# Expert phase: half-tile (rest) units finish their down projection one unit later instead of two, with the engine schedules realigned

A Trainium2 kernel in raw Bass, reviewed for correctness before it was run.

## The reference

~~~python
import numpy as np
import jax
import jax.numpy as jnp
def _softmax(x, axis=-1):
    return jax.nn.softmax(x, axis=axis)
def _gelu(x):
    return jax.nn.gelu(x, approximate=True)
def _silu(x):
    return jax.nn.silu(x)
def _sigmoid(x):
    return jax.nn.sigmoid(x)
def _layernorm(x, axis=-1, eps=1e-05):
    m = jnp.mean(x, axis=axis, keepdims=True)
    v = jnp.var(x, axis=axis, keepdims=True)
    return (x - m) / jnp.sqrt(v + eps)
def _scatter_add(tgt, idx, src, axis=0):
    return tgt.at[idx].add(src)
def _segment_sum(src, seg, n):
    return jax.ops.segment_sum(src, seg, n)
kernel_name = 'mk_adaln_d1_jaxref_r4_9c84b6'
def setup_inputs(seed: int=0):
    np.random.seed(seed)
    _w = jnp.asarray
    def _L0_attn_setup():
        import jax, jax.numpy as jnp
        import numpy as np
        ROPE_THETA = 10000.0
        def rope(t, rot_dim):
            S = t.shape[-2]
            half = rot_dim // 2
            inv_freq = 1.0 / ROPE_THETA ** (jnp.arange(0, rot_dim, 2, dtype=jnp.float32) / rot_dim)
            freqs = jnp.arange(S, dtype=jnp.float32)[:, None] * inv_freq[None, :]
            freqs = jnp.repeat(freqs, 2, axis=-1)
            cos, sin = (jnp.cos(freqs), jnp.sin(freqs))
            t_rot, t_pass = (t[..., :rot_dim], t[..., rot_dim:])
            x = t_rot.reshape(*t_rot.shape[:-1], half, 2)
            rh = jnp.stack([-x[..., 1], x[..., 0]], axis=-1).reshape(t_rot.shape)
            t_rot = t_rot * cos + rh * sin
            return jnp.concatenate([t_rot, t_pass], axis=-1)
        def feature_map(x):
            norm = jnp.sqrt(jnp.sum(x * x, axis=-1, keepdims=True))
            return x / jnp.maximum(norm, 1e-12)
        key = jax.random.key(seed)
        kx, kwi, kwo = jax.random.split(key, 3)
        B, S, D = (8, 1024, 512)
        scale = 0.02
        return {'X': jax.random.normal(kx, (B, S, D), dtype=jnp.float32), 'W_in': jax.random.normal(kwi, (3 * D, D), dtype=jnp.float32) * scale, 'b_in': jnp.zeros((3 * D,), dtype=jnp.float32), 'W_out': jax.random.normal(kwo, (D, D), dtype=jnp.float32) * scale, 'b_out': jnp.zeros((D,), dtype=jnp.float32)}
    _L0_attn_in = _L0_attn_setup()
    def _L0_ffn_setup():
        import jax, jax.numpy as jnp
        import numpy as np
        H = 512
        E = 64
        I = 128
        SI = 128
        TOP_K = 8
        B, T = (2, 128)
        key = jax.random.key(seed)
        ks = jax.random.split(key, 8)
        s = 0.02
        return {'h': jax.random.normal(ks[0], (B, T, H), jnp.float32), 'gate_w': jax.random.normal(ks[1], (E, H), jnp.float32) * s, 'gu_w': jax.random.normal(ks[2], (E, 2 * I, H), jnp.float32) * s, 'dp_w': jax.random.normal(ks[3], (E, H, I), jnp.float32) * s, 'sh_gate_w': jax.random.normal(ks[4], (SI, H), jnp.float32) * s, 'sh_up_w': jax.random.normal(ks[5], (SI, H), jnp.float32) * s, 'sh_down_w': jax.random.normal(ks[6], (H, SI), jnp.float32) * s, 'sh_gate1_w': jax.random.normal(ks[7], (1, H), jnp.float32) * s}
    _L0_ffn_in = _L0_ffn_setup()
    _L0_c = _w((lambda *s: np.random.randn(*s).astype(np.float32) * 0.05)(4, 512))
    _L0_wmod = _w((lambda *s: np.random.randn(*s).astype(np.float32) * 0.05)(512, 6 * 512) * 512 ** (-0.5))
    _d = {'L0_attn_X': _L0_attn_in['X'], 'L0_attn_W_in': _L0_attn_in['W_in'], 'L0_attn_b_in': _L0_attn_in['b_in'], 'L0_attn_W_out': _L0_attn_in['W_out'], 'L0_attn_b_out': _L0_attn_in['b_out'], 'L0_ffn_gate_w': _L0_ffn_in['gate_w'], 'L0_ffn_gu_w': _L0_ffn_in['gu_w'], 'L0_ffn_dp_w': _L0_ffn_in['dp_w'], 'L0_ffn_sh_gate_w': _L0_ffn_in['sh_gate_w'], 'L0_ffn_sh_up_w': _L0_ffn_in['sh_up_w'], 'L0_ffn_sh_down_w': _L0_ffn_in['sh_down_w'], 'L0_ffn_sh_gate1_w': _L0_ffn_in['sh_gate1_w'], 'L0_c': _L0_c, 'L0_wmod': _L0_wmod}
    _x0 = _d['L0_attn_X']
    _d['L0_attn_X'] = jax.random.normal(jax.random.fold_in(jax.random.key(seed), 1), (4, 512, 512), dtype=_x0.dtype)
    del _x0
    return _d
def reference(L0_attn_X, L0_attn_W_in, L0_attn_b_in, L0_attn_W_out, L0_attn_b_out, L0_ffn_gate_w, L0_ffn_gu_w, L0_ffn_dp_w, L0_ffn_sh_gate_w, L0_ffn_sh_up_w, L0_ffn_sh_down_w, L0_ffn_sh_gate1_w, L0_c, L0_wmod):
    def _L0_attn_ref(X, W_in, b_in, W_out, b_out):
        import jax, jax.numpy as jnp
        import numpy as np
        ROPE_THETA = 10000.0
        def rope(t, rot_dim):
            S = t.shape[-2]
            half = rot_dim // 2
            inv_freq = 1.0 / ROPE_THETA ** (jnp.arange(0, rot_dim, 2, dtype=jnp.float32) / rot_dim)
            freqs = jnp.arange(S, dtype=jnp.float32)[:, None] * inv_freq[None, :]
            freqs = jnp.repeat(freqs, 2, axis=-1)
            cos, sin = (jnp.cos(freqs), jnp.sin(freqs))
            t_rot, t_pass = (t[..., :rot_dim], t[..., rot_dim:])
            x = t_rot.reshape(*t_rot.shape[:-1], half, 2)
            rh = jnp.stack([-x[..., 1], x[..., 0]], axis=-1).reshape(t_rot.shape)
            t_rot = t_rot * cos + rh * sin
            return jnp.concatenate([t_rot, t_pass], axis=-1)
        def feature_map(x):
            norm = jnp.sqrt(jnp.sum(x * x, axis=-1, keepdims=True))
            return x / jnp.maximum(norm, 1e-12)
        D = X.shape[-1]
        QKV = jnp.einsum('bsd,ed->bse', X, W_in) + b_in
        Q, K, V = jnp.split(QKV, 3, axis=-1)
        rot_dim = D // 2
        Q = rope(Q, rot_dim)
        K = rope(K, rot_dim)
        A = jnp.sum(feature_map(K) * V, axis=-2)
        Y = A[:, None, :] * Q
        Y = jnp.einsum('bsd,ed->bse', Y, W_out) + b_out
        return Y + X
    def _L0_ffn_ref(h, gate_w, gu_w, dp_w, sh_gate_w, sh_up_w, sh_down_w, sh_gate1_w):
        import jax, jax.numpy as jnp
        import numpy as np
        H = 512
        E = 64
        I = 128
        SI = 128
        TOP_K = 8
        B, T = (2, 128)
        Bb, Tt, Hh = h.shape
        x = h.reshape(Bb * Tt, Hh)
        N = x.shape[0]
        logits = x @ gate_w.T
        topv, topi = jax.lax.top_k(logits, TOP_K)
        rw = jax.nn.softmax(topv.astype(jnp.float32), axis=-1).astype(x.dtype)
        W = jnp.zeros((N, E), x.dtype).at[jnp.arange(N)[:, None], topi].set(rw)
        gu = jnp.einsum('nh,eih->nei', x, gu_w)
        gate, up = (gu[..., :I], gu[..., I:])
        inter = jax.nn.silu(gate) * up
        inter_w = inter * W[:, :, None]
        out = jnp.einsum('nei,ehi->nh', inter_w, dp_w)
        sh_inter = jax.nn.silu(x @ sh_gate_w.T) * (x @ sh_up_w.T)
        sh_out = sh_inter @ sh_down_w.T
        sh_g = jax.nn.sigmoid(x @ sh_gate1_w.T)
        out = out + sh_g * sh_out
        return out.reshape(Bb, Tt, Hh)
    x = L0_attn_X
    mod = (_silu(L0_c) @ L0_wmod).reshape(L0_c.shape[0], 6, 1, -1)
    sa, ca, ga, sb, cb, gb = (mod[:, 0], mod[:, 1], mod[:, 2], mod[:, 3], mod[:, 4], mod[:, 5])
    ga = (2 * (ga >= 0) - 1) * jnp.maximum(jnp.abs(ga), 0.25)
    gb = (2 * (gb >= 0) - 1) * jnp.maximum(jnp.abs(gb), 0.25)
    h = _layernorm(x, axis=-1) * (1 + ca) + sa
    x = x + ga * _L0_attn_ref(h, L0_attn_W_in, L0_attn_b_in, L0_attn_W_out, L0_attn_b_out)
    h = _layernorm(x, axis=-1) * (1 + cb) + sb
    x = x + gb * _L0_ffn_ref(h, L0_ffn_gate_w, L0_ffn_gu_w, L0_ffn_dp_w, L0_ffn_sh_gate_w, L0_ffn_sh_up_w, L0_ffn_sh_down_w, L0_ffn_sh_gate1_w)
    return x
_drawn_inputs = setup_inputs
def setup_inputs(seed=0):
    import zlib
    import numpy as np
    out = dict(_drawn_inputs(seed))
    spreads = {'L0_attn_b_in': (0.0, 0.312), 'L0_attn_b_out': (0.0, 0.35)}
    factors = {'L0_ffn_gate_w': 8.0,
     'L0_ffn_gu_w': 8.0,
     'L0_ffn_dp_w': 8.0,
     'L0_ffn_sh_gate_w': 8.0,
     'L0_ffn_sh_up_w': 8.0,
     'L0_ffn_sh_down_w': 8.0,
     'L0_ffn_sh_gate1_w': 8.0}
    for name, (base, spread) in spreads.items():
        noise = np.random.default_rng([zlib.crc32(name.encode()), seed]).standard_normal(out[name].shape)
        drawn = base * np.exp(spread * noise) if base else spread * noise
        out[name] = jnp.asarray(drawn.astype(out[name].dtype))
    for name, factor in factors.items():
        out[name] = (out[name] * factor).astype(out[name].dtype)
    return out
~~~

## The kernel before

This version passed the check below.

Parts that the change does not touch are left out, as marked.

~~~python
from contextlib import ExitStack
import numpy as np
import concourse.bass as bass
from concourse import mybir
ALU = mybir.AluOpType
ACT = mybir.ActivationFunctionType
F32 = mybir.dt.float32
BF16 = mybir.dt.bfloat16
I32 = mybir.dt.int32
U32 = mybir.dt.uint32
P = 128
BATCH = 4
SEQ = 512
D = 512
KC = D // P
TPB = SEQ // P
TOKENS = BATCH * SEQ
TILES = TOKENS // P
ROT = D // 2
HALF = ROT // 2
EXPERTS = 64
TOPK = 8
INNER = 128
EV = EXPERTS + 1
GU = 2 * INNER
WROW = KC * GU + D
WSLOTS = 4
SLOT_COLS = TOKENS // P
PAIRS = TOKENS * TOPK
XW = D + EXPERTS
ROUND = 8
YBUFS = 4
RING = 4
PAIR = 2 * 128
TURN_AHEAD = 2
STORE_BACK = 2
FIXED = 2
HALF_TILE = P // 2
HALVES = range(2)
REST = 18
REST_HALVES = 2 * REST
LISTED = 8
FIRST_LISTED = EXPERTS - LISTED + 1
LAP_EXPERTS = ROUND // FIXED
LAPS = (LISTED + TOKENS * TOPK // (FIXED * P) + LAP_EXPERTS - 1) // LAP_EXPERTS
LIST = ROUND * (LAPS + 1)
OWN_LAPS = LISTED // LAP_EXPERTS
EVX = EV + LISTED
COUNT_AT, CUM_AT, ROWS_AT, REST_AT, LIST_AT = 1, 2, 3, 4, 5
REST_AFTER = [22 + 2 * (42 * m // 17) for m in range(REST)]
BODY = []
for n in range(FIXED * (FIRST_LISTED - 1)):
    BODY.append((1 + n // FIXED, n % FIXED))
    if n + 1 in REST_AFTER:
        BODY.append((None, REST_AFTER.index(n + 1)))
BODY_TILES = len(BODY)
REST_TILE = [t for t in range(BODY_TILES) if BODY[t][0] is None]
UNIT = []
for t in range(BODY_TILES):
    if BODY[t][0] is None:
        UNIT.append((t,))
    elif BODY[t][1] == 0:
        UNIT.append((t, t + 1))
BODY_UNITS = len(UNIT)
for q in range(LAP_EXPERTS + 1):
    UNIT.append((BODY_TILES + FIXED * q, BODY_TILES + FIXED * q + 1))
REST_UNIT = [u for u in range(BODY_UNITS) if len(UNIT[u]) == 1]
assert len(REST_TILE) == REST and REST_UNIT[-1] < BODY_UNITS - 2 and BODY_UNITS % 2 == 0 and sorted(t for u in UNIT[:BODY_UNITS] for t in u) == list(range(BODY_TILES))
SWAPPED = EV * SLOT_COLS
DUMMY_COL = 2 * SWAPPED
BACK = 5
SOON = 2
FIRST_SUMS = 12
EARLY = 2
LATE = TOPK - EARLY
BY_PE = 4
NMOD = 6
LN_EPS = 1e-5
NEG = -3.0e38
ROOT_GUESS = 1.8348545e-20
C_ID, C_TRI, C_TRIX, C_FLAT = 0, 128, 256, 256 + EVX
C_DUMMY = C_FLAT + LIST
C_STEP = C_DUMMY + REST_HALVES
C_NEXT = C_STEP + 1
CONSTS = C_NEXT + 1
PICKS = [(7, 6, 5), (4, 3), (2, 1), (0,)]
PARTS = [(1, 4), (4, 6), (6, 8), (8, 12), (12, 38), (38, EXPERTS + 1)]
LAST_PARTS = (4, 5)
PART_OF_EXPERT = {e: i for i, (a, b) in enumerate(PARTS) for e in range(a, b)}
# ... lines 90 to 96 left out
def build(nc, x_in, w_in, b_col, b_row, w_out, b_out, gates, experts, c_t, w_mod, tables, rope_rows,
          rope_cols, out):
    slots = nc.dram_tensor("slot_table", [P * EXPERTS * SLOT_COLS, 1], I32)
    h2_rows = nc.dram_tensor("h2_rows", [TOKENS, XW], F32)
    y_rows = nc.dram_tensor("y_rows", [PAIRS, D], F32)
    h2t_kept = nc.dram_tensor("h2t_kept", [P, KC * SEQ], F32)
    mod_rows = nc.dram_tensor("mod_rows", [BATCH, NMOD * D], F32)
    ctx = ExitStack()
    with ctx:
        def sb(name, shape, dt=F32):
            return ctx.enter_context(nc.sbuf_tensor(name, shape, dt))
        def sem(name):
            return ctx.enter_context(nc.semaphore(name))
# ... lines 110 to 240 left out
        bank = [ctx.enter_context(nc.psum_tensor(f"bank{i}", [P, 512], F32)) for i in range(8)]
        sum_bank = [bank[i] for i in (0, 1, 2, 3, 6)]
        QUAD = P // TPB
# ... lines 244 to 338 left out
        s_rest_gu = sem("s_rest_gu")
        s_rest_down = sem("s_rest_down")
        s_xg = [sem(f"s_xg{i}") for i in range(ROUND)]
        s_gid = sem("s_gid")
# ... lines 343 to 374 left out
        FIRST_TURN = (3, 5, 6, 7)
        LAST = BATCH - 1
        KEPT, HELD = 1, 2
# ... lines 378 to 382 left out
        HT = TPB // 2
# ... lines 384 to 402 left out
        def _(sp):
# ... lines 404 to 473 left out
            def load_listed(u, q):
                e = sp.value_load(plan[1][:, bass.ds(u * FIXED, 1)], min_val=1, max_val=EXPERTS)
                sp.dma_start(fixed_w[q], experts[bass.ds(e, 1)].rearrange("o p w -> (o p) w")).then_inc(s_ws[q], 16)
            def rest_expert(n, h):
                return sp.value_load(rest[0:1, 1, 2 * n + h:2 * n + h + 1], min_val=1, max_val=EXPERTS)
            def load_rest_gu(n):
                for h in HALVES:
                    e = rest_expert(n, h)
                    sp.dma_start(rest_w[h][:, 0:KC * GU], experts[bass.ds(e, 1), :, 0:KC * GU].rearrange("o p w -> (o p) w")).then_inc(s_rest_gu, 16)
            def load_rest_down(n):
                for h in HALVES:
                    e = rest_expert(n, h)
                    sp.dma_start(rest_w[h][:, KC * GU:WROW], experts[bass.ds(e, 1), :, KC * GU:WROW].rearrange("o p w -> (o p) w")).then_inc(s_rest_down, 16)
            by_lane = slots[:, :].rearrange("(p c) w -> p (c w)", p=P)
            def load_table(i):
                a, b = PARTS[i]
                sp.dma_start(tbl[:, a * SLOT_COLS:b * SLOT_COLS], by_lane[:, (a - 1) * SLOT_COLS:(b - 1) * SLOT_COLS]).then_inc(s_tbl[min(i, LAST_PARTS[0])], 16)
            def picks_in(i):
                sp.wait_ge(s_scat_last[i], 16 * TPB * len(PICKS[i]))
            load_fixed(1)
            sp.wait_ge(s_scat[0], 16 * TOPK * TPB * 2)
            sp.wait_ge(s_scat[1], 16 * TOPK * TPB)
            picks_in(0)
            load_table(0)
            load_fixed(2)
            sp.wait_ge(s_ws[1], 16)
            load_fixed(3)
            picks_in(1)
            load_table(1)
            load_fixed(4)
            def next_fixed(e):
                sp.wait_ge(s_d, FIXED * e)
                load_fixed(e + WSLOTS)
            picks_in(2)
            load_table(2)
            next_fixed(1)
            picks_in(3)
            for i in range(3, len(PARTS)):
                load_table(i)
            for h in HALVES:
                sp.dma_start(tbl[rows_of(1 - h), SWAPPED + SLOT_COLS:2 * SWAPPED], by_lane[rows_of(h), :]).then_inc(s_swapped, 16)
            next_fixed(2)
            next_fixed(3)
            assert REST_UNIT[0] > 4
            sp.wait_ge(s_shd, TILES)
            sp.wait_ge(s_rest, 2)
            load_rest_gu(0)
            load_rest_down(0)
            def next_rest_gu(u):
                n = REST_UNIT.index(u) + 1
                sp.wait_ge(s_G, u + 1)
                if n < REST:
                    load_rest_gu(n)
            def after_down(t):
                e, n = BODY[t]
                sp.wait_ge(s_d, t + 1)
                if e is None:
                    if n + 1 < REST:
                        load_rest_down(n + 1)
                elif e + WSLOTS < FIRST_LISTED:
                    load_fixed(e + WSLOTS)
                else:
                    sp.wait_ge(s_plan, 2)
                    load_listed(e + WSLOTS - FIRST_LISTED, (e - 1) % WSLOTS)
            for u in range(BODY_UNITS + 1):
                if u in REST_UNIT:
                    next_rest_gu(u)
                if u - 2 in REST_UNIT:
                    after_down(UNIT[u - 2][0])
                if u > 3 and u - 1 not in REST_UNIT:
                    after_down(UNIT[u - 1][1])
            def slot_free(r, q):
                sp.wait_ge(s_d, listed_tile(r, FIXED * (q + 1)))
                apart(sp)
            used = laps_used(sp)
            last = used - 1
            with sp.If(used > OWN_LAPS):
                with sp.Fori(1, LAPS) as r:
                    with sp.If(r < last):
                        for q in range(LAP_EXPERTS):
                            slot_free(r - 1, q)
                            load_listed(r * LAP_EXPERTS + q, q)
            listed_at = sp.value_load(size[0:1, 1:2], min_val=0, max_val=FIXED * LAPS * LAP_EXPERTS)
            def all_landed(e):
                tiles = listed_at + (BODY_TILES + FIXED * (e + 1 - FIRST_LISTED))
                for j, landed in enumerate(s_sc):
                    sp.wait_ge(landed, ((tiles + (YBUFS - 1 - j)) >> (YBUFS.bit_length() - 1)) * 16)
                    apart(sp)
            def read_early(k, groups):
                all_landed(EXPERTS - (TOPK - 1 - k))
                for g in groups:
                    sp.dma_start(early[k][g], y_view[g, :, TOPK - 1 - k, :]).then_inc(s_early[k], 16)
            def read_back(g, h):
                sp.dma_start(back_half[g % BACK][h], y_view[g, :, h * LATE // 2:(h + 1) * LATE // 2, :]).then_inc(s_fl[g % BACK][h], 16)
            for q in range(LAP_EXPERTS):
                slot_free(last - 1, q)
                load_listed(last * LAP_EXPERTS + q, q)
                if q >= 1:
                    read_early((q - 1) // 2, range(TILES // 2 * ((q - 1) % 2), TILES // 2 * ((q - 1) % 2 + 1)))
            read_early(1, range(TILES // 2, TILES))
            all_landed(EXPERTS - LATE // 2)
            for g in range(2):
                read_back(g, 1)
            for g in range(2, BACK):
                slot_free(last, g - 2)
                read_back(g, 1)
            def refill_second(g):
                sp.wait_ge(s_row3, g - BACK + 1)
                if g >= 2 * BACK:
                    sp.wait_ge(s_pre, g - 2 * BACK + 1)
                read_back(g, 1)
            for q in range(WSLOTS):
                sp.wait_ge(s_ws[q], used * 16 + (FIRST_LISTED - 1) // WSLOTS * 16)
                apart(sp)
            for j, landed in enumerate(s_sc):
                sp.wait_ge(landed, used * (16 * ROUND // YBUFS) + 16 * ((BODY_TILES + YBUFS - 1 - j) // YBUFS))
                apart(sp)
            for g in range(BACK):
                read_back(g, 0)
                refill_second(BACK + g)
            for g in range(TILES):
                if g + BACK < TILES:
                    sp.wait_ge(s_ft, g + 1)
                    read_back(g + BACK, 0)
                sp.wait_ge(s_fo, g + 1)
                sp.dma_start(out_view[:, g:g + 1, :], x_tiles[:, g:g + 1, :]).then_inc(s_out, 16)
                if 2 * BACK <= g + 2 * BACK - 1 < TILES:
                    refill_second(g + 2 * BACK - 1)
            sp.wait_ge(s_out, 16 * TILES)
        @block.gpsimd
        def _(pool):
            pool.iota(tbl[:, :], pattern=[[0, DUMMY_COL + 1]], base=PAIRS, channel_multiplier=0).then_inc(s_fill, 1)
            pool.iota(pair[:, :, :], pattern=[[P * TOPK, TILES], [1, TOPK]], base=0, channel_multiplier=TOPK).then_inc(s_fill, 1)
            pool.iota(first_row[:, :], pattern=[[TOKENS, EXPERTS]], base=0, channel_multiplier=0).then_inc(s_fill, 1)
            def put_pair(b, i, k, done):
                pool.indirect_dma_start(
                    out=slots[:, :], out_offset=bass.IndirectOffsetOnAxis(ap=place[b % 2][:, i, k:k + 1], axis=0),
                    in_=pair[:, b * TPB + i, k:k + 1], in_offset=None).then_inc(done, 16)
# ... lines 612 to 680 left out
            def put_body(t):
                e, n = BODY[t]
                if t >= BODY_TILES - STORE_BACK:
                    put_listed(0, t - BODY_TILES)
                elif e is None:
                    put_rows(t, t, sid_rest[:, n:n + 1])
                else:
# ... lines 688 to 733 left out
        def _(sc):
# ... lines 735 to 753 left out
            def key_norms(b, tiles=range(TPB)):
                for i in tiles:
                    sc.wait_ge(s_kro, TPB * b + i + 1)
                    if i == 0 and b:
                        sc.wait_ge(s_rn, b)
                    if i == 0 and b == 2:
                        sc.wait_ge(s_shi, 1)
                    if i or b:
# ... lines 762 to 779 left out
            def turned_h2(b, part=range(KC)):
                if b == HELD:
                    sc.wait_ge(s_kept, 16)
                elif b:
                    sc.wait_ge(s_shg, b)
                else:
# ... lines 786 to 856 left out
            def take_x(u, r):
                for i, n in enumerate(UNIT[u]):
                    sc.wait_ge(s_T, tile_count(n, r) + 1)
                    if u >= 2:
# ... lines 861 to 863 left out
            def silu(u, r):
                sc.wait_ge(s_G, unit_count(u, r) + 1)
                if u >= 2:
                    sc.wait_ge(s_in, unit_count(u, r) - 1)
                if u in REST_UNIT:
                    sc.activation(act[u % 2][:, 0:INNER], rest_bank[:, 0:INNER], ACT.Silu).then_inc(s_sl, 1)
                else:
# ... lines 871 to 907 left out
            for u in range(BODY_UNITS):
                take_x(u + 1, 0)
                for t in UNIT[u]:
                    own_body(t)
                silu(u, 0)
# ... lines 913 to 928 left out
        def _(ve):
# ... lines 930 to 1010 left out
            VA = TPB * 6 + 11
            VQ = 4 + 1
            def keys_values(b, tiles=range(TPB), between=None):
                for i in tiles:
# ... lines 1015 to 1032 left out
                    ve.nop().then_inc(s_kvr, 1)
                    if i == 0 and b:
                        ve.wait_ge(s_as, b)
                    ve.tensor_tensor(kv[:, i, :], kb, vb, ALU.mult).then_inc(s_kvp, 1)
# ... lines 1037 to 1076 left out
            VD = 5 + TPB
# ... lines 1078 to 1114 left out
            VB = 3 * TPB + 12
# ... lines 1116 to 1181 left out
            VC = 3 + 3 * TPB
# ... lines 1183 to 1347 left out
            def rest_rows():
                t0.mark(ve.scalar_tensor_tensor(out=rest_f[:, 0, :], in0=plan_bank[0:1, 0:REST_HALVES], scalar=float(2 * FIXED),
                                                in1=const[0:1, C_FLAT:C_FLAT + REST_HALVES], op0=ALU.add, op1=ALU.add))
                t0.mark(ve.tensor_scalar(rest_f[:, 1, :], plan_bank[0:1, 40:40 + REST_HALVES], float(EXPERTS), None, ALU.min))
                t0.mark(ve.tensor_copy(cum_listed[:, :], plan_bank[0:EVX, 81:82]))
                t0.mark(ve.tensor_scalar(size_f[:, 0:1], plan_bank[0:1, 80:81], float(ROUND - 1), None, ALU.add))
                step(t0, ve.tensor_scalar(size_f[:, 1:2], plan_bank[0:1, 80:81], -float(FIXED * LISTED), None, ALU.add))
                ve.nop().then_inc(s_rest, 1)
            def rest_lists():
                t0.mark(ve.tensor_scalar(rest_f[:, 2, :], rest_f[:, 0, :], float(2 * SWAPPED), 5000.0, ALU.is_ge, ALU.mult))
                t0.mark(ve.tensor_copy(rest[:, 1, :], rest_f[:, 1, :]))
                t0.mark(ve.tensor_copy(rest_i[:, 1, :], const[0:1, C_FLAT:C_FLAT + REST_HALVES]))
                step(t0, ve.tensor_copy(size[:, :], size_f[:, :]))
                t0.mark(ve.tensor_scalar(size[:, 0:1], size[:, 0:1], ROUND.bit_length() - 1, None, ALU.logical_shift_right))
                step(t0, ve.tensor_tensor(rest_f[:, 0, :], rest_f[:, 0, :], rest_f[:, 2, :], ALU.add))
                step(t0, ve.tensor_tensor(rest_f[:, 0, :], rest_f[:, 0, :], const[0:1, C_DUMMY:C_DUMMY + REST_HALVES], ALU.min))
                step(t0, ve.tensor_copy(rest_i[:, 0, :], rest_f[:, 0, :]))
                step(t0, ve.tensor_tensor(rest_i[:, 1, :], rest_i[:, 1, :], rest_i[:, 0, :], ALU.bitwise_xor))
                t0.mark(ve.tensor_scalar(rest_i[:, 0, :], rest_i[:, 0, :], 1, None, ALU.logical_shift_right))
                step(t0, ve.tensor_scalar(rest_i[:, 1, :], rest_i[:, 1, :], 1, None, ALU.bitwise_and))
                t0.mark(ve.tensor_copy(rest_f[:, 0, :], rest_i[:, 0, :]))
                step(t0, ve.tensor_copy(rest_f[:, 1, :], rest_i[:, 1, :]))
                step(t0, ve.scalar_tensor_tensor(out=rest_f[:, 0, :], in0=rest_f[:, 1, :], scalar=float(SWAPPED), in1=rest_f[:, 0, :],
                                                 op0=ALU.mult, op1=ALU.add))
                ve.tensor_copy(rest[:, 0, :], rest_f[:, 0, :]).then_inc(s_rest, 1)
            def mark_past():
                ve.tensor_scalar(past_listed[:, :], const[0:EVX, C_FLAT:C_FLAT + LIST], cum_listed[:, 0:1], None,
                                 ALU.is_ge).then_inc(s_past, 1)
            def gated(u, r):
                ve.wait_ge(s_sl, unit_count(u, r) + 1)
                if u >= RING:
                    ve.wait_ge(s_d, tile_count(UNIT[u - RING][-1], r) + 1)
                if isinstance(r, int) and r == 0:
                    if u == COUNT_AT:
                        take_over()
                    if u == CUM_AT:
                        take_cum()
                    if u == ROWS_AT:
                        rest_rows()
                    if u == LIST_AT:
                        take_listed()
                if u in REST_UNIT:
                    ve.tensor_tensor(inter[u % RING][:, 0:INNER], rest_bank[:, INNER:GU], act[u % 2][:, 0:INNER], ALU.mult).then_inc(s_in, 1)
                else:
                    ve.tensor_tensor(inter[u % RING], pair_bank[u % 2][:, PAIR:2 * PAIR], act[u % 2], ALU.mult).then_inc(s_in, 1)
                if isinstance(r, int) and r == 0:
                    if u == COUNT_AT:
                        count_over()
                    if u == CUM_AT:
                        cumulate()
                    if u == ROWS_AT:
                        mark_past()
                    if u == REST_AT:
                        rest_lists()
                    if u == LIST_AT:
                        plan_listed()
            def take_y(n, r):
                t = tile_count(n, r)
                ve.wait_ge(s_d, t + 1)
                ve.wait_ge(s_wgt, t + 1)
                if n >= YBUFS:
                    ve.wait_ge(s_sc[n % YBUFS], 16 * (n // YBUFS) + r * (16 * ROUND // YBUFS))
                ve.tensor_scalar(yb[n % YBUFS], bank[4 + n % 2][:, :], wgt[:, n % ROUND:n % ROUND + 1], None, ALU.mult).then_inc(s_y, 1)
            def take_inter(u):
                ve.wait_ge(s_I, REST_UNIT.index(u) + 1)
                ve.tensor_copy(inter[u % RING][:, P:2 * P], rest_bank[:, GU:GU + P]).then_inc(s_iT, 1)
            def taken(u, r):
                for b in [u - 2] * (u - 2 in REST_UNIT) + [u - 1] * (u >= 1 and u - 1 not in REST_UNIT):
                    for n in UNIT[b]:
                        take_y(n, r)
            def lists(t):
                if t == 6:
                    list_fixed(2)
                if t == 10:
                    list_fixed(3)
                if t == 12:
                    for i in LAST_PARTS:
                        list_fixed(i)
                if t == 14:
                    list_rest(0)
                if t + 10 in REST_TILE[1:]:
                    list_rest(REST_TILE.index(t + 10))
                if t + ROUND >= BODY_TILES:
                    list_listed(0, t + ROUND - BODY_TILES)
            assert REST_TILE[0] > 16 and REST_TILE[1] > 24
            for u in range(BODY_UNITS):
                for t in UNIT[u]:
                    lists(t)
                if u - 1 in REST_UNIT:
                    take_inter(u - 1)
                gated(u, 0)
                taken(u, 0)
            def lap(r):
                for q in range(LAP_EXPERTS):
                    u = BODY_UNITS + q
                    for j in range(FIXED * q, FIXED * q + FIXED):
                        list_listed(r, j + ROUND)
                    gated(u, r)
                    taken(u, r)
            used = laps_used(ve)
            for r in range(OWN_LAPS):
                lap(r)
            with ve.If(used > OWN_LAPS):
                with ve.Fori(OWN_LAPS, LAPS) as r:
                    with ve.If(r < used):
                        lap(r)
            taken(BODY_UNITS, used)
            tf = Tally(s_fm)
            def late_pair(g):
                part = back[g % BACK]
                ve.wait_ge(s_fl[g % BACK][1], 16 * (g // BACK + 1))
                step(tf, ve.tensor_tensor(part[4], part[4], part[5], ALU.add))
                ve.tensor_tensor(early[0][g], early[0][g], part[4], ALU.add).then_inc(s_pre, 1)
            paired = {}
            def early_pair(g):
                paired[g] = tf.mark(ve.tensor_tensor(early[0][g], early[0][g], early[1][g], ALU.add))
            for k in range(EARLY):
                ve.wait_ge(s_early[k], 16 * TILES)
            for g in range(FIRST_SUMS):
                early_pair(g)
            for g in range(TILES):
                if g + FIRST_SUMS < TILES:
                    early_pair(g + FIRST_SUMS)
                ve.wait_ge(s_fm, paired[g])
                if g >= BACK:
                    ve.wait_ge(s_pre, g - BACK + 1)
                ve.wait_ge(s_ft, g + 1)
                step(tf, ve.tensor_tensor(early[0][g], early[0][g], sum_bank[g % BACK][:, :], ALU.add))
                step(tf, ve.tensor_tensor(early[0][g], early[0][g], rows_g[:, g // TPB, :], ALU.mult))
                ve.tensor_tensor(x_at(g), x_at(g), early[0][g], ALU.add).then_inc(s_fo, 1)
                if g + BACK < TILES:
                    ve.wait_ge(s_fm, paired[g + BACK])
                    late_pair(g + BACK)
        @block.tensor
        def _(pe):
            pe.wait_ge(s_silu, 1)
            def modulate(m, chunks=range(KC)):
                for k in chunks:
                    if m == 0:
                        pe.wait_ge(s_wmod_part[k], 16)
                    elif k == 0:
                        pe.wait_ge(s_wmod[m], 16)
                    mm = pe.matmul(mod_bank[m], silu_c[:, k * BATCH:(k + 1) * BATCH], wmod[m][:, k, :],
# ... lines 1491 to 1522 left out
            def turn_h(b, part=range(KC)):
                for c in part:
                    if c < 2 and b >= 2:
                        pe.wait_ge(s_h2T, KC * (b - 1))
                    if c < 2 and b:
                        pe.wait_ge(s_hT, KC * b)
                    if c >= 2:
# ... lines 1530 to 1535 left out
            def keys_values(b, *groups):
                if b:
                    pe.wait_ge(s_hT, KC * (b + 1))
                for i, j in groups or [(i, j) for i in range(TPB) for j in range(2)]:
                    if i or b:
                        pe.wait_ge(s_kvr, 2 * TPB * b + 2 * (i - 1) + j + 1)
                    if i == 0 and b >= 2:
                        pe.wait_ge(s_sht, TPB - 1 + j)
                    for k in range(KC):
                        if b == 0 and i == 0:
                            pe.wait_ge(s_hT, k + 1)
                        mm = pe.matmul(bank[2 + j][:, :], hT[:, k, i * P:(i + 1) * P],
                                       win[:, k, (j + 1) * D:(j + 2) * D], start=(k == 0), stop=(k == KC - 1))
                    mm.then_inc(s_kv, 1)
            def queries(b, part=range(KC)):
                for c in part:
                    if c < 2 and b:
                        pe.wait_ge(s_or, TPB * b)
                    if c >= 2:
# ... lines 1555 to 1650 left out
            def shared_down(b, tiles=range(TPB)):
                pe.wait_ge(s_shi, b + 1)
                pe.wait_ge(s_dw, b + 1)
                for i in tiles:
                    if b == 0 and i >= 2:
                        pe.wait_ge(s_sht, i - 1)
                    if b == KEPT and i == 2:
                        pe.wait_ge(s_rd, BATCH)
                    if b == HELD and i >= 2:
                        pe.wait_ge(s_sht, TPB * KEPT + i - 1)
                    if b == LAST and i >= 2:
                        pe.wait_ge(s_sht, TPB * HELD + i - 1)
                    if b == LAST and i < 2:
                        pe.wait_ge(s_sht, TPB * KEPT + i + 3)
                    pe.matmul(bank[down_banks[b][i]][:, :], inter_of[b][:, i * P:(i + 1) * P], down_w[b],
# ... lines 1666 to 1696 left out
            for b in range(BATCH):
                for i in range(TPB):
                    project(b, i)
                    if i == 0 and b + 1 < BATCH:
                        turn_h(b + 1, range(2, KC))
                    if b == 1:
# ... lines 1703 to 1737 left out
            def turn(u, r):
                for n in UNIT[u]:
                    t = tile_count(n, r)
                    pe.wait_ge(s_xg[n % ROUND], 16 * (n // ROUND + 1) + r * 16)
                    if n >= 2:
                        pe.wait_ge(s_xT, t - 1)
                    for k in range(KC):
                        mm = pe.transpose(bank[n % 2][:, k * P:(k + 1) * P], xg[n % ROUND][:, k * P:(k + 1) * P], ident)
                    mm.then_inc(s_T, 1)
            def gate_up(u, r, w):
                if u >= 2:
                    pe.wait_ge(s_in, unit_count(u, r) - 1)
                pe.wait_ge(s_xT, tile_count(UNIT[u][-1], r) + 1)
                for j in range(2):
                    for k in range(KC):
                        at = k * GU + j * INNER
                        mm = pe.matmul(pair_bank[u % 2][:, j * PAIR:(j + 1) * PAIR], w[:, at:at + INNER], xT[u % 2][:, k, :],
                                       start=(k == 0), stop=(k == KC - 1))
                mm.then_inc(s_G, 1)
            def gate_up_rest(u):
                n = REST_UNIT.index(u)
                if n:
                    pe.wait_ge(s_iT, n)
                pe.wait_ge(s_xT, UNIT[u][0] + 1)
                for k in range(KC):
                    for h in HALVES:
                        mm = pe.matmul(rest_bank[rows_of(h), 0:GU], xT[u % 2][:, k, rows_of(h)], rest_w[h][:, k * GU:(k + 1) * GU],
                                       start=(k == 0), stop=(k == KC - 1), tile_position=(0, h * HALF_TILE))
                mm.then_inc(s_G, 1)
            def down(u, r, w):
                pe.wait_ge(s_in, unit_count(u, r) + 1)
                for i, n in enumerate(UNIT[u]):
                    if n >= 2:
                        pe.wait_ge(s_y, tile_count(n, r) - 1)
                    pe.matmul(bank[4 + n % 2][:, :], inter[u % RING][:, i * P:(i + 1) * P], w[:, KC * GU:WROW],
                              start=True, stop=True).then_inc(s_d, 1)
            def down_rest(u):
                n = UNIT[u][0]
                pe.wait_ge(s_iT, REST_UNIT.index(u) + 1)
                pe.wait_ge(s_y, n - 1)
                for h in HALVES:
                    mm = pe.matmul(bank[4 + n % 2][rows_of(h), :], inter[u % RING][:, P + h * HALF_TILE:P + (h + 1) * HALF_TILE],
                                   rest_w[h][:, KC * GU:WROW], start=True, stop=True, tile_position=(0, h * HALF_TILE))
                mm.then_inc(s_d, 1)
            def turn_inter(u):
                pe.wait_ge(s_in, u + 1)
                pe.transpose(rest_bank[:, GU:GU + P], inter[u % RING][:, 0:INNER], ident).then_inc(s_I, 1)
            def flat_rest(to):
                pe.matmul(to[0:1, 0:REST_HALVES], half_step[:, :], past_halves[:, :], start=True, stop=True)
                pe.matmul(to[0:1, 40:40 + REST_HALVES], ones1[0:EV, :], past_halves[:, :], start=True, stop=True)
                pe.matmul(to[0:1, 80:81], listed[:, :], ones1[0:EVX, :], start=True, stop=True)
                pe.matmul(to[0:EVX, 81:82], const[0:EVX, C_TRIX:C_TRIX + EVX], listed[:, :], start=True, stop=True)
            def plan_step(u):
                if u == COUNT_AT:
                    pe.wait_ge(s_rd, BATCH)
                    pe.matmul(plan_bank[0:EV, 0:1], seen[:, TPB, :], ones_bf[:, 0:1], start=True, stop=True)
                if u == CUM_AT:
                    pe.wait_ge(s_past, 1)
                    pe.matmul(plan_bank[0:EV, 0:1], const[0:EV, C_TRIX:C_TRIX + EV], over_halves[:, :], start=True, stop=True)
                if u == ROWS_AT:
                    pe.wait_ge(s_past, 2)
                    flat_rest(plan_bank)
                if u == LIST_AT:
                    pe.wait_ge(s_past, 3)
                    pe.matmul(plan_bank[0:1, 0:LIST], list_step[:, :], past_listed[:, :], start=True, stop=True)
                    pe.matmul(plan_bank[0:1, LIST:2 * LIST], const[0:EVX, C_NEXT:C_NEXT + 1], past_listed[:, :], start=True, stop=True)
            def slot_of(u):
                return fixed_w[(u - BODY_UNITS if u >= BODY_UNITS else BODY[UNIT[u][0]][0] - 1) % WSLOTS]
            def downs(u, r):
                if u - 2 in REST_UNIT:
                    n = REST_UNIT.index(u - 2)
                    pe.wait_ge(s_rest_down, 32 * (n + 1))
                    down_rest(u - 2)
                if u >= 1 and u - 1 not in REST_UNIT:
                    down(u - 1, r, slot_of(u - 1))
            def body(u):
                turn(u + 1, 0)
                if u == 0:
                    pe.wait_ge(s_sht, TPB * (HELD + 1))
                if u == 1:
                    pe.wait_ge(s_sht, TILES)
                plan_step(u)
                if u in REST_UNIT:
                    pe.wait_ge(s_rest_gu, 32 * (REST_UNIT.index(u) + 1))
                    gate_up_rest(u)
                else:
                    e = BODY[UNIT[u][0]][0]
                    pe.wait_ge(s_ws[(e - 1) % WSLOTS], 16 * ((e - 1) // WSLOTS + 1))
                    gate_up(u, 0, slot_of(u))
                if u - 1 in REST_UNIT:
                    turn_inter(u - 1)
                downs(u, 0)
            def lap(r):
                for q in range(LAP_EXPERTS):
                    u = BODY_UNITS + q
                    turn(u + 1, r)
                    pe.wait_ge(s_ws[q], r * 16 + 16 * ((FIRST_LISTED - 1) // WSLOTS + 1))
                    gate_up(u, r, fixed_w[q])
                    downs(u, r)
            pe.wait_ge(s_shi, BATCH)
            turn(0, 0)
            for u in range(BODY_UNITS):
                body(u)
            used = laps_used(pe)
            for r in range(OWN_LAPS):
                lap(r)
            with pe.If(used > OWN_LAPS):
                with pe.Fori(OWN_LAPS, LAPS) as r:
                    with pe.If(r < used):
                        lap(r)
            end = listed_tile(used, 0)
            downs(BODY_UNITS, used)
            def late_row(g, k):
                pe.wait_ge(s_fl[g % BACK][k // (LATE // 2)], 16 * (g // BACK + 1))
                return pe.matmul(sum_bank[g % BACK][:, :], ident, back[g % BACK][k], start=(k == BY_PE - 1), stop=(k == BY_PE - 2))
            pe.wait_ge(s_xT, end + TURN_AHEAD)
            apart(pe)
            for g in range(BACK):
                for k in range(BY_PE - 1, LATE):
                    mm = late_row(g, k)
                mm.then_inc(s_row3, 1)
            for g in range(TILES):
                for k in range(BY_PE - 2):
                    late_row(g, k)
                late_row(g, BY_PE - 2).then_inc(s_ft, 1)
                n = g + BACK - 1
                if BACK <= n < TILES:
                    pe.wait_ge(s_fo, n - BACK + 1)
                    late_row(n, BY_PE - 1).then_inc(s_row3, 1)
def _constants():
    c = np.zeros((P, CONSTS), np.float32)
    c[:, C_ID:C_ID + P] = np.eye(P)
    c[:, C_TRI:C_TRI + P] = np.triu(np.ones((P, P)), 1)
    c[:EVX, C_TRIX:C_TRIX + EVX] = np.triu(np.ones((EVX, EVX)))
    c[:, C_FLAT:C_FLAT + LIST] = np.arange(LIST)
    c[:, C_DUMMY:C_DUMMY + REST_HALVES] = 2 * DUMMY_COL + np.arange(REST_HALVES) % 2
    c[:EV, C_STEP] = SLOT_COLS
    c[EXPERTS, C_STEP] = FIRST_LISTED * SLOT_COLS - (EXPERTS * SLOT_COLS + FIXED)
    c[EV:EVX, C_STEP] = SLOT_COLS
    c[EVX - 1, C_STEP] = 1e5
    c[:EVX, C_NEXT] = 1
    c[EXPERTS, C_NEXT] = FIRST_LISTED - EXPERTS
    inv = (1.0 / np.float32(10000.0) ** (np.arange(0, ROT, 2, dtype=np.float32) / np.float32(ROT))).astype(np.float32)
    freqs = np.arange(SEQ, dtype=np.float32)[:, None] * inv[None, :]
    cos = np.cos(freqs.astype(np.float64)).astype(np.float32)
    sin = np.sin(freqs.astype(np.float64)).astype(np.float32)
    by_row = lambda a: np.ascontiguousarray(a.reshape(TPB, P, ROT).transpose(1, 0, 2))
    rows = np.stack([by_row(np.concatenate([cos, cos], 1)), by_row(np.concatenate([-sin, sin], 1))])
    cols = np.ascontiguousarray(np.stack([cos.T, sin.T]))
    return c, rows, cols
def _layout(i):
    g = {n: np.asarray(a) for n, a in i.items()}
    order = np.concatenate([np.arange(0, ROT, 2), np.arange(1, ROT, 2), np.arange(ROT, D)])
    qkv = np.concatenate([order, D + order, 2 * D + order])
    chunks = lambda a: np.ascontiguousarray(a.reshape(KC, P, -1).transpose(1, 0, 2))
    w_in = chunks(g["L0_attn_W_in"][qkv].T)
    b_in = g["L0_attn_b_in"][qkv]
    w_out = chunks(g["L0_attn_W_out"].T[order])
# ... lines 1896 to 1909 left out
def kernel(**inputs):
# ... lines 1911 to 1914 left out
    for name, a in _layout(inputs).items():
        arrays[f"in_{name}"] = a
        args.append(nc.dram_tensor(f"in_{name}", a.shape, mybir.dt.from_np(a.dtype), kind="ExternalInput").ap())
    out = nc.dram_tensor("out_dram", (TOKENS, D), F32, kind="ExternalOutput").ap()
# ... lines 1919 to 1922 left out
~~~

## The change

Each rest unit packs 64 rows of two experts into one tile and needs an extra transpose of its gated activations before the down projection. The change gives these units the same cadence as ordinary pairs: the transpose is issued at the start of the next unit, ahead of that unit's gate and up matmuls, and the down projection follows them. The vector engine then takes the rest tile's result one unit earlier, and the sync engine reloads the rest down weights one unit earlier. The special cases for `u - 2` disappear from all three schedules.

~~~diff
--- before.py
+++ after.py
@@ -537,12 +537,10 @@
                     load_listed(e + WSLOTS - FIRST_LISTED, (e - 1) % WSLOTS)
             for u in range(BODY_UNITS + 1):
                 if u in REST_UNIT:
                     next_rest_gu(u)
-                if u - 2 in REST_UNIT:
-                    after_down(UNIT[u - 2][0])
-                if u > 3 and u - 1 not in REST_UNIT:
-                    after_down(UNIT[u - 1][1])
+                if u > 3:
+                    after_down(UNIT[u - 1][-1])
             def slot_free(r, q):
                 sp.wait_ge(s_d, listed_tile(r, FIXED * (q + 1)))
                 apart(sp)
             used = laps_used(sp)
@@ -1411,10 +1409,10 @@
             def take_inter(u):
                 ve.wait_ge(s_I, REST_UNIT.index(u) + 1)
                 ve.tensor_copy(inter[u % RING][:, P:2 * P], rest_bank[:, GU:GU + P]).then_inc(s_iT, 1)
             def taken(u, r):
-                for b in [u - 2] * (u - 2 in REST_UNIT) + [u - 1] * (u >= 1 and u - 1 not in REST_UNIT):
-                    for n in UNIT[b]:
+                if u:
+                    for n in UNIT[u - 1]:
                         take_y(n, r)
             def lists(t):
                 if t == 6:
                     list_fixed(2)
@@ -1803,16 +1801,17 @@
                     pe.matmul(plan_bank[0:1, LIST:2 * LIST], const[0:EVX, C_NEXT:C_NEXT + 1], past_listed[:, :], start=True, stop=True)
             def slot_of(u):
                 return fixed_w[(u - BODY_UNITS if u >= BODY_UNITS else BODY[UNIT[u][0]][0] - 1) % WSLOTS]
             def downs(u, r):
-                if u - 2 in REST_UNIT:
-                    n = REST_UNIT.index(u - 2)
-                    pe.wait_ge(s_rest_down, 32 * (n + 1))
-                    down_rest(u - 2)
-                if u >= 1 and u - 1 not in REST_UNIT:
+                if u - 1 in REST_UNIT:
+                    pe.wait_ge(s_rest_down, 32 * (REST_UNIT.index(u - 1) + 1))
+                    down_rest(u - 1)
+                elif u:
                     down(u - 1, r, slot_of(u - 1))
             def body(u):
                 turn(u + 1, 0)
+                if u - 1 in REST_UNIT:
+                    turn_inter(u - 1)
                 if u == 0:
                     pe.wait_ge(s_sht, TPB * (HELD + 1))
                 if u == 1:
                     pe.wait_ge(s_sht, TILES)
@@ -1823,10 +1822,8 @@
                 else:
                     e = BODY[UNIT[u][0]][0]
                     pe.wait_ge(s_ws[(e - 1) % WSLOTS], 16 * ((e - 1) // WSLOTS + 1))
                     gate_up(u, 0, slot_of(u))
-                if u - 1 in REST_UNIT:
-                    turn_inter(u - 1)
                 downs(u, 0)
             def lap(r):
                 for q in range(LAP_EXPERTS):
                     u = BODY_UNITS + q
~~~

## The check

The check is the build for the chip, then a run in the instruction-level simulator with its race detector on. The run must end, and the outputs must be finite and agree with the reference within bounds. The ways it can end:

A. it passes
B. a data race: two accesses to the same memory (SBUF, PSUM or DRAM) that nothing orders, a PSUM bank conflict among them
C. a semaphore race: a wait that different increments can meet, or an increment or clear that is not ordered with a wait and can change what the wait sees
D. deadlock or hang: instructions wait on each other for ever, whether the build finds the cycle, the simulator stops, or the run times out
E. NaN or inf turns up in an output or on the way
F. wrong values: finite, but they differ from the reference by more than the check allows
G. a read of memory that was never written or still holds another tile's data, or an access out of bounds
H. the build refuses the kernel: no space, an operand or instruction that the hardware rules do not allow, or a check of the builder such as low-precision accumulation
I. the chip stops the program with an error

## The review, before the run

**Schedule facts.** `REST_AFTER` is 22, 26, 30, 36, … 106. The rest units are therefore 11, 14, 17, 21, … 70, out of 74 body units. They are at least three apart and never adjacent. Unit 73 is an ordinary pair, so the laps never reach the rest branch. Call a rest unit R and its tile n. `UNIT[R-1]` is (n-2, n-1) and `UNIT[R+1]` is (n+1, n+2).

**Order of `s_d`.** Body R runs `down(R-1)`, which leaves `s_d` at n. Body R+1 runs `down_rest(R)`, giving n+1. Body R+2 runs tiles n+1 and n+2. Increments still follow tile order, so every `s_d >= t + 1` wait names the right matmul. The first half's matmul in `down_rest` carries no increment. The Trainium skill's TensorE page says matmuls complete in program order, so the second half's increment covers it.

**Moved transpose, the place of least trust.** Tensor order in body R+1 is now `turn(R+2)`, `turn_inter(R)`, `gate_up(R+1)`, `down_rest(R)`.
- `turn_inter` waits for `s_in >= R+1`, that is, `gated(R)`. That needs `silu(R)`, which needs `s_G` from body R. It also needs the down of unit R-4, issued in body R-3.
- The vector engine reaches `gated(R)` after taking unit R-2, whose down ran in body R-1. None of these waits on body R+1.
- At iteration R+1 the vector engine runs `take_inter(R)`, then `gated(R+1)`. `s_I` now comes before `gate_up(R+1)`, earlier than before. `down_rest` waits for `s_iT`, and that copy precedes `gated(R+1)`. No cycle forms.

**`rest_bank`.** Scalar and vector reads of the gate and up columns end before `s_in`, so the transpose does not meet them. The next `gate_up_rest` waits `s_iT >= n` (there n is the rest index), so the copy out has ended. `gate_up(R+1)` is always an ordinary unit and writes `pair_bank`, so swapping it with the transpose touches no common bank.

**Banks 4 and 5.** `down_rest` waits `s_y >= n-1`, so tile n-2 has left the same bank. It was taken at vector iteration R. In body R+2, tile n+1 needs tile n-1 (taken at iteration R), and tile n+2 needs tile n (now taken at R+1). Both precede it.

**`inter` ring.** `gated(R+4)` waits for `s_d` of unit R's last tile. That matmul follows both the transpose and the down reads. `take_inter` writes columns P:2P only after `gated(R)` waited for the down of unit R-4.

**`yb` and scatters.** `take_y(n)` at iteration R+1 waits for the scatter of tile n-4, which was taken at iteration R-1. Tiles n+1 and n+2 wait for n-3 and n-2. The distance is at least two iterations, as for ordinary units. The shown use of `wgt` gets the same cadence as an ordinary unit.

**Rest weights.** `after_down(UNIT[u - 1][-1])` selects tile n for a rest unit and the second tile for a pair. `load_rest_down(n+1)` (rest index) follows `s_d` of the rest tile. The tensor engine's wait `32 * (index + 1)` precedes that matmul, so increments of two loads cannot mix. The gate/up reload still follows `s_G`.

**Sync engine progress.** At u = R+1 it now waits for `down_rest(R)` in body R+1. That body needs an expert whose load was issued at about u = R-3 or earlier, and rest down weights issued at least two units earlier. No load that body R+1 needs sits behind the new wait.

**Edges.** `u > 3` still leaves units 0 to 2 to `next_fixed`. `range(BODY_UNITS + 1)` covers unit 73. `taken(BODY_UNITS, used)` and `downs(BODY_UNITS, used)` select unit 73 as before, and u = 0 is skipped in both.

Shapes, dtypes, matmul flags and arithmetic are unchanged. The remaining doubt is a wait in the omitted scalar or GpSimd code, but results only come earlier for those engines.

A 93%, B 2%, C 1%, D 2.5%, E 0.3%, F 0.7%, G 0.3%, H 0.1%, I 0.1%.

Forecast: A

## The result

The version passed the check. It also gave the right result on a Trainium2 chip.

## Which parts matter

Each of these was run through the same check:

- the change without its part at lines 541 to 544 (from `if u - 2 in REST_UNIT:`) of the kernel before: passed the check
- the change without its part at lines 1415 to 1416 (from `for b in [u - 2] * (u - 2 in REST_UNIT) + [u - 1] * (u >= 1 and u - 1 `) of the kernel before: passed the check
- the change without its part at lines 1807 to 1811 (from `if u - 2 in REST_UNIT:`) of the kernel before: passed the check

## Why

**Units.** The change moves the down projection of a rest unit R (single tile n), and the steps that follow it, one unit earlier. `REST_AFTER` gives 22, 26, 30, 36 and so on to 106, which puts the rest units at 11, 14, 17, 21 and so on to 70 of 74. Any two are at least three apart, so R-2, R-1, R+1 and R+2 are ordinary pairs and unit 73 is a pair.

**Transpose before its reader.** On the tensor engine, body R+1 is now `turn(R+2)`, `turn_inter(R)`, `gate_up(R+1)`, `down_rest(R)`. The transpose waits on `pe.wait_ge(s_in, u + 1)`, raised by the vector engine's `gated(R)`. That needs the silu of unit R, whose `s_G` comes from body R, and the down of unit R-4, issued in body R-3. Nothing in that chain stands behind the transpose.

`down_rest(R)` then waits on `pe.wait_ge(s_iT, REST_UNIT.index(u) + 1)`. The vector engine raises it in `take_inter(R)`, which comes before `gated(R+1)` in its loop. A slip that placed `turn_inter` after `downs` in the same body would hang: `down_rest` would wait for `s_iT`, `take_inter` for `s_I`, and the transpose that raises `s_I` would stand behind `down_rest`. Not run.

**The rest bank.** The gate and up columns have been read once `s_in` is raised: the silu read precedes `s_sl`, and `gated` waits for that. The next `gate_up_rest` waits on `pe.wait_ge(s_iT, n)`, so the copy out of the transposed columns has ended.

**Banks 4 and 5.** `down_rest` waits on `pe.wait_ge(s_y, n - 1)`, so tile n-2 has left the bank; the vector engine takes it at iteration R. Tile n+2 needs tile n taken, which now happens at iteration R+1. The down order is still tile order, so `s_d >= t + 1` still names the right tile.

**Weights.** `after_down(UNIT[u - 1][-1])` selects the only tile of a rest unit and the second of a pair. With `[0]` a pair's slot could be reloaded while the second down still reads it. Not run.

**What the partial runs show.** Each of three parts was left out alone, and each run passed.
- With the old sync part, the rest tile's wait and the next rest down load come one step later, still in tile order. The next rest down is at least three units away.
- With the old `taken`, tile n is taken at iteration R+2, after `gated(R+2)`. Tile n+2's down waits for it, and the gate and up of R+2 that the vector engine needs come before that down in tensor order.
- With the old `downs`, vector iteration R+1 waits for a down issued in body R+2. In the printed code, `gate_up(R+2)` needs only `gated(R)` from the vector engine, which is already past.

So these three parts need not all move together. Their agreement is held by semaphores that count tiles and units, not by matching positions.

**Not settled.** No run is shown with the transpose left in its old place. In the printed code it would still precede `downs`, so only the overlap should change; not run. No timing is shown. The definitions of `rest_bank` and `pair_bank` and parts of the scalar and GpSimd code are not printed, so for those the passing runs are the evidence.

## On a chip

The result states that this version also gave the right output on a Trainium2 chip, so the simulator pass does not stand alone. Nothing shown gives its speed there or covers other inputs, and the Trainium skill's page "PSUM — Partial Sum Buffer" says the hardware does not arbitrate or stall a bank collision but raises an error, so the semaphores around `rest_bank` and banks 4 and 5 must hold at the chip's own timing.

## The review in hindsight

The forecast was right. The deciding step was tracing `turn_inter(R)` in its new place back through `s_in`, the silu and the down of unit R-4, and finding "None of these waits on body R+1." Counting the rest units and finding them "at least three apart" closed the arguments over banks 4 and 5 and `yb`, since it makes the two units on either side ordinary pairs.

One closing sentence is too strong: "results only come earlier for those engines". With the transpose first, `gate_up(R+1)` stands behind `s_in >= R+1`, where its own wait asks only for R. Its `s_G`, which the scalar engine's `silu` waits for, can therefore come later. The printed part of the scalar loop points to this being harmless: it runs `silu(R)` before it needs anything from body R+1, and `turn(R+2)`, which `take_x` waits for, still precedes the transpose. The review's trace of the chain supports the same conclusion, but that sentence does not.

## What to carry to other kernels

When work moves to another position in one engine's stream, list the waits that now stand in front of the instructions it jumped over, and trace each back to an increment that is not behind it. Where semaphores count tiles, check that the increments keep tile order; here the sync part, the vector engine's `taken` and the tensor engine's `downs` could each, alone, keep the old schedule and still pass. Count the positions of special units from their formula before relying on what their neighbours are.
